# A change to a kernel

A Trainium2 kernel in raw Bass. Each change is traced through the code before it is run; then its result is given, and at the end why.

## The inputs

The reference program's inputs, by name, type and shape:

~~~text
x: float32 [50000, 128]
src: int32 [25000]
dst: int32 [25000]
L0_gnn_W1: float32 [128, 256]
L0_gnn_b1: float32 [256]
L0_gnn_W2: float32 [256, 128]
L0_gnn_b2: float32 [128]
L1_gnn_W_msg: float32 [128, 128]
L1_gnn_b_msg: float32 [128]
L1_gnn_W_att: float32 [256, 1]
L1_gnn_b_att: float32 [1]
L1_gnn_W_ih: float32 [384, 128]
L1_gnn_b_ih: float32 [384]
L1_gnn_W_hh: float32 [384, 128]
L1_gnn_b_hh: float32 [384]
L1_gnn_gamma: float32 [128]
L1_gnn_beta: float32 [128]
~~~

## The kernel

This version passes the check below. Parts that the changes do not touch are left out, as marked.

~~~python
from contextlib import ExitStack
import concourse.bass as bass
import numpy as np
from concourse import mybir
N = 50000
E = 25000
D = 128
P = 128
J = 4
GN = J * P
NG = -(-N // GN)
NP = NG * GN
NT = NG * J
TAIL = N - (NG - 1) * GN
U = 4
KEPT = 54
FREE = NG - KEPT
HS = 7
HU = 2 * HS
ET = -(-E // P)
EP = ET * P
EL = EP + P
DM = D + 2
FAST_COLS = ((0, 172), (172, 170), (342, 170))
W = len(FAST_COLS)
WT = W * NG
WIDE = 2 * P
BACK = max(at - P * w for w, (at, n) in enumerate(FAST_COLS))
NOWHERE = 1000.0
PAD_DST = 65535
SKIP = 1 << 20
SURE = 1e30
LN_EPS = 1e-5
BN_EPS = 1e-5
ALU = mybir.AluOpType
ACT = mybir.ActivationFunctionType
AX_X = mybir.AxisListType.X
F32 = mybir.dt.float32
I32 = mybir.dt.int32
F16 = mybir.dt.float16
BF16 = mybir.dt.bfloat16
class Mode:
    def __init__(self, cols, wide, shifts, parts, landings):
        self.cols = cols
        self.wide, self.shifts, self.parts = wide, shifts, parts
        self.landings = landings
    def gathered(self, n, g):
        per_group = 16 * self.landings
        return g.dma(4, self.landings) + per_group * n * groups_of_slot(g.slot(4), 4)
SLOW = Mode([(P * j, P) for j in range(J)], P, [0] * J, [[(j, 0)] for j in range(J)], 1)
FAST = Mode(FAST_COLS, WIDE, [at - P * w for w, (at, n) in enumerate(FAST_COLS)],
            [[(w, P * (j - w)) for w in (j - 1, j) if 0 <= w < W] for j in range(J)], W)
class Group:
    def __init__(self, i, c, kept=None, unroll=U):
        self.i, self.c, self.unroll = i, c, unroll
        self.index = i * unroll + c
        self.fixed = isinstance(i, int)
        self.kept = self.index >= FREE if self.fixed else kept
    def slot(self, k):
        return self.c % k
    def done(self):
        return self.i * self.unroll + (self.c + 1)
    def freed(self, k):
        return self.i * self.unroll + (self.c + 1 - k)
    def pairs(self):
        return self.i * (self.unroll // 2) + (self.c + 1) // 2
    def dma(self, k, n=1):
        return self.i * (16 * n * (self.unroll // k)) + 16 * n * (self.c // k + 1)
    def dma_freed(self, k, n=1):
        return self.i * (16 * n * (self.unroll // k)) + 16 * n * (self.c // k)
def groups_of_slot(u, k):
    return len(range(u, NG, k))
def wait_all_dmas(eng, slots, n=1, groups=NG):
    for u, sem in enumerate(slots):
        eng.wait_ge(sem, 16 * n * len(range(u, groups, len(slots))))
def wait(eng, sem, value):
    if isinstance(value, int) and value <= 0:
        return
    eng.wait_ge(sem, value)
def in_register(eng, value):
    return value if isinstance(value, int) else eng.to_reg(value)
def run_pass(eng, step, lag, kept_only=False, unroll=U):
    def at(i, u, kept=None):
        def group_of(stage_lag):
            g = Group(i, u - stage_lag, kept, unroll)
            return None if g.fixed and not (FREE if kept_only else 0) <= g.index < NG else g
        return group_of
    first, border, last = -(-(lag + unroll) // unroll), FREE // unroll, NG // unroll
    if not kept_only:
        for t in range(first * unroll):
            step(at(t // unroll, t % unroll))
        with eng.Fori(first, border) as i:
            for u in range(unroll):
                step(at(i, u, False))
    for t in range(border * unroll, (border + first) * unroll):
        step(at(t // unroll, t % unroll))
    with eng.Fori(border + first, last) as i:
        for u in range(unroll):
            step(at(i, u, True))
    for t in range(last * unroll, NG + lag):
        step(at(t // unroll, t % unroll))
def build_gnn(nc, x, src, dst, w1, b1, w2, b2, wmsg, bmsg, watt, batt, wih, bih, whh, bhh, gamma, beta, out):
    ctx = ExitStack()
    with ctx:
        def sb(name, shape, dt=F32):
            return ctx.enter_context(nc.sbuf_tensor(name, shape, dt))
        def sem(name):
            return ctx.enter_context(nc.semaphore(name))
        def sems(name, k):
            return [sem(f"{name}{u}") for u in range(k)]
        XP = nc.dram_tensor("XP", [NG, P, J * D], F32).ap()
        G2 = nc.dram_tensor("G2", [NG, P, J * D], F32).ap()
        MT = nc.dram_tensor("MT", [NG, P, J * DM], F32).ap()
        SUM = nc.dram_tensor("SUM", [NG, P, J * D], F32).ap()
        SUMM = nc.dram_tensor("SUMM", [NG, P, J * DM], F32).ap()
        OWN = nc.dram_tensor("OWN", [NG, P, J * D], F32).ap()
        YT = nc.dram_tensor("YT", [NG, P, GN], F32).ap()
        HT = nc.dram_tensor("HT", [FREE, P, GN], F32).ap()
        HN = nc.dram_tensor("HN", [FREE, P, GN], F32).ap()
        AD = nc.dram_tensor("AD", [NG, J, P], F32).ap()
# ... lines 121 to 125 left out
        def group_of_table(table, g):
            return table[bass.ds(g.index, 1)].rearrange("a p n -> (a p) n")
        bank = [ctx.enter_context(nc.psum_tensor(f"bank{b}", [P, 512], F32)) for b in range(8)]
# ... lines 129 to 131 left out
        after = sb("after", [P, P])
# ... lines 133 to 135 left out
        w2_sb = sb("w2_sb", [P, 2, D])
# ... lines 137 to 147 left out
        ROWI = sb("ROWI", [P, WT], I32)
        LOC = sb("LOC", [P, J * NG])
        WD = sb("WD", [P, J * NG])
        DINV = sb("DINV", [P, NT])
        DSQ = sb("DSQ", [P, NT])
        slow_i = sb("slow_i", [P, 1], I32)
        def several(name, n, shape, dt=F32):
            return [sb(f"{name}{u}", shape, dt) for u in range(n)]
# ... lines 156 to 172 left out
        def two(name, shape, dt=F32):
            return [sb(f"{name}{u}", shape, dt) for u in range(2)]
# ... lines 175 to 194 left out
        keep = sb("keep", [P, KEPT * GN])
        def kept(g, at=0, n=GN):
            return keep[:, bass.ds((g.index - FREE) * GN + at, n)]
        spare = [tile[:].rearrange("p j d -> p (j d)") for tile in gath]
        spare_i = [rows.bitcast(I32) for rows in spare]
        dst_e, src_e = spare_i[0][:, 0:ET], spare_i[0][:, ET:2 * ET]
        hi_i, lo_i = spare_i[1][:, 0:ET], spare_i[1][:, ET:2 * ET]
        hi_f, lo_f = spare[2][:, 0:ET], spare[2][:, ET:2 * ET]
        deg = spare[3][:, 0:NT]
        win_one, win_q, win_run, win_deg = (tile[:, at:at + W * P].rearrange("p (w e) -> p w e", w=W)
                                            for tile in onehot for at in (0, W * P))
        first_steps = ExitStack()
        def early(name, shape, dt=F32):
            return first_steps.enter_context(nc.sbuf_tensor(name, shape, dt))
        oh_hi = early("oh_hi", [P, HS, NT], BF16)
        oh_lo = early("oh_lo", [P, HS, P], BF16)
        tile_h = early("tile_h", [P, NT], F16)
        root = early("root", [P, NT])
        t_a = early("t_a", [P, NT])
        t_b = early("t_b", [P, NT])
        bound_r = early("bound_r", [P, W, NG])
        bound_c = early("bound_c", [P, W])
        inside_c = early("inside_c", [P, W])
# ... lines 218 to 222 left out
        c_row = early("c_row", [P, W, ET], I32)
        c_rowf = early("c_rowf", [P, W, ET])
        c_less = early("c_less", [P, ET])
        start_i = early("start_i", [P, W], I32)
        win_src = early("win_src", [P, W, P], I32)
        win_dst = early("win_dst", [P, W, P], I32)
        win_t = early("win_t", [P, W, P], I32)
        win_u = early("win_u", [P, W, P], I32)
        win_sf = early("win_sf", [P, W, P])
        win_df = early("win_df", [P, W, P])
        win_ok = early("win_ok", [P, W, P])
        win_loc = early("win_loc", [P, W, P])
        win_eq = early("win_eq", [P, W + 1, P])
        win_wd = early("win_wd", [P, W, P])
        held = early("held", [P, 1])
        unsorted = early("unsorted", [P, 1])
        wih_sb = early("wih_sb", [P, 3 * D])
        wm_sb = early("wm_sb", [P, D])
        bm_row = early("bm_row", [P, D])
        wa_sb = early("wa_sb", [P, D])
        waT_sb = early("waT_sb", [P, D])
        first_steps.close()
        pages = several("page", 28, [P, J * DM])[::-1]
        def names(*counts):
            left = iter(pages)
            return [[next(left)[:, 0:GN] for _ in range(n)] for n in counts]
        s_x, s_o = names(4, 4)
        a_x, a_xb, a_s, a_T, a_h0, a_h1, a_g, a_r = names(4, 4, 2, 2, 2, 2, 4, 4)
# ... lines 251 to 258 left out
        consts = sem("consts")
        oh_ready = sem("oh_ready")
        oh_used = sem("oh_used")
# ... lines 262 to 281 left out
        a_oh, a_agg, a_xbs, a_scaled, a_trc, a_hid, a_relu, a_out, a_gs, a_rs = (
            sem("a_" + k) for k in "oh agg xb scaled trc hid relu out g r".split())
# ... lines 284 to 293 left out
        W_LOADS = 15
        CONSTS = 14
        ROUND = 16 * FREE // 4
        def general_clear(sp, n, table, width):
            flag = sp.value_load(slow_i[0:1, 0:1], min_val=0, max_val=1)
            with sp.If(flag > 0):
                with sp.Fori(0, NG) as g:
                    sp.dma_start(table[bass.ds(g, 1)].rearrange("a p n -> (a p) n"), zeros[:, 0:J * width])\
                      .then_inc(gen["clear"], 16)
# ... lines 303 to 324 left out
        def general_act(act, n):
            flag = act.value_load(slow_i[0:1, 0:1], min_val=0, max_val=1)
            with act.If(flag > 0):
                q = gen
                with act.Fori(0, ET) as t:
                    act.wait_ge(q["msg"], t + 1)
                    nc.scalar.activation(e_att[:, 1:2], e_att[:, 0:1], ACT.Sigmoid).then_inc(q["att"], 1)
        def general_tensor(pe, n, width):
            flag = pe.value_load(slow_i[0:1, 0:1], min_val=0, max_val=1)
            q = gen
            with pe.If(flag > 0):
                with pe.Fori(0, ET) as t:
                    pe.wait_ge(q["idx"], t + (n * ET + 1))
                    nc.tensor.transpose(bank[5][:, 0:P], e_col[:], ident[:]).then_inc(q["colT"], 1)
                    pe.wait_ge(q["same"], t + (n * ET + 1))
                    nc.tensor.matmul(bank[6][:, 0:width], e_same[:], e_msg[:, 0:width], start=True, stop=True).then_inc(q["prod"], 1)
# ... lines 341 to 394 left out
            def scale(group_of):
                if (g := group_of(0)) and not g.kept:
                    k = g.slot(4)
                    wait(sp, s_done, g.freed(4))
                    sp.dma_start(s_x[k], group_of_table(x, g)).then_inc(x_in[k], 16)
                if g := group_of(3):
                    k = g.slot(4)
                    done, half = in_register(sp, g.done()), in_register(sp, g.done() - FREE)
                    wait(sp, s_done, done)
                    if g.kept:
                        wait(sp, s_half, half)
                    sp.dma_start(group_of_table(XP, g), s_o[k]).then_inc(s_st[k], 16)
# ... lines 407 to 410 left out
            def conv(group_of):
                if (g := group_of(0)) and not g.kept:
                    k = g.slot(4)
                    wait(sp, a_xbs, g.freed(4))
                    wait(sp, a_scaled, g.freed(4))
                    sp.dma_start(a_x[k], group_of_table(x, g)).then_inc(x_in[k], 16)
                if g := group_of(6):
                    k = g.slot(4)
                    wait(sp, a_gs, g.done())
                    sp.dma_start(group_of_table(G2, g), a_g[k]).then_inc(a_st[k], 16)
                    wait(sp, a_rs, g.done())
                    sp.dma_start(group_of_table(OWN, g), a_r[k]).then_inc(a_st[k], 16)
# ... lines 423 to 471 left out
            def final(group_of):
                if g := group_of(0):
                    k = g.slot(4)
                    wait(sp, o_tr, g.freed(4))
                    if not g.kept:
                        wait(sp, o_q, g.freed(4))
                        sp.dma_start(o_h[k], group_of_table(HT, g)).then_inc(h_in[k], 16)
                    sp.dma_start(o_y[k], group_of_table(YT, g)).then_inc(o_iny[k], 16)
                if g := group_of(9):
                    k = g.slot(4)
                    wait(sp, o_oo, g.done())
                    sp.dma_start(group_of_table(out, g), o_o[k]).then_inc(o_st[k], 16)
# ... lines 484 to 486 left out
        def _(pool):
            exact = dict(allow_small_or_imprecise_dtypes=True)
            nc.gpsimd.iota(bound_c[:, 0:1], [[0, 1]], base=FAST_COLS[0][0], channel_multiplier=GN, **exact).then_inc(consts, 1)
            nc.gpsimd.iota(bound_c[:, 1:2], [[0, 1]], base=FAST_COLS[1][0], channel_multiplier=GN, **exact).then_inc(consts, 1)
            nc.gpsimd.iota(bound_c[:, 2:3], [[0, 1]], base=FAST_COLS[2][0], channel_multiplier=GN, **exact).then_inc(consts, 1)
            nc.gpsimd.iota(bound_r[:, 0, :], [[GN, NG]], base=FAST_COLS[0][0], channel_multiplier=0, **exact).then_inc(consts, 1)
            nc.gpsimd.iota(bound_r[:, 1, :], [[GN, NG]], base=FAST_COLS[1][0], channel_multiplier=0, **exact).then_inc(consts, 1)
            nc.gpsimd.iota(bound_r[:, 2, :], [[GN, NG]], base=FAST_COLS[2][0], channel_multiplier=0, **exact).then_inc(consts, 1)
            nc.gpsimd.iota(tile_h[:], [[1, NT]], base=0, channel_multiplier=0, **exact).then_inc(consts, 1)
            nc.gpsimd.memset(ones[:], 1.0).then_inc(consts, 1)
            nc.gpsimd.iota(iota_b[:], [[1, BACK + WIDE]], base=-BACK, channel_multiplier=0, **exact).then_inc(consts, 1)
            nc.gpsimd.iota(part_n[:], [[0, 1]], base=0, channel_multiplier=1, **exact).then_inc(consts, 1)
            nc.gpsimd.memset(win_one[:], 1.0).then_inc(consts, 1)
            for w, (at, n) in enumerate(FAST_COLS):
                last = nc.gpsimd.memset(inside_c[:, w:w + 1], float(n))
            last.then_inc(consts, 1)
            pool.wait_ge(consts, 12)
            nc.gpsimd.affine_select(out=ident[:], in_=ones[:], compare_op=ALU.is_equal, fill=0.0, base=0,
                                    pattern=[[-1, P]], channel_multiplier=1).then_inc(consts, 1)
            nc.gpsimd.affine_select(out=after[:], in_=ones[:], compare_op=ALU.is_gt, fill=0.0, base=0,
                                    pattern=[[-1, P]], channel_multiplier=1).then_inc(consts, 1)
            pool.wait_ge(coarse, 3)
            for w in range(W):
                nc.gpsimd.indirect_dma_start(c_row[0:NG, w, :], None, dst[0:EP].rearrange("(a b) -> a b", b=ET),
                                             bass.IndirectOffsetOnAxis(ap=coarse_i[0:NG, w:w + 1], axis=0)).then_inc(c_rows, 16)
            pool.wait_ge(starts_sb, 1)
            for arr, win in ((src, win_src), (dst, win_dst)):
                flat = arr.rearrange("(a b) -> a b", b=1)
                for w in range(W):
                    nc.gpsimd.indirect_dma_start(win[0:NG, w, :], None, flat,
                                                 bass.IndirectOffsetOnAxis(ap=start_i[0:NG, w:w + 1], axis=0)).then_inc(windows, 16)
            def gathers(n, rows, sums, width, used_rows):
                last_row = pool.to_reg(NP - 1)
                flag = pool.value_load(slow_i[0:1, 0:1], min_val=0, max_val=1)
                with pool.If(flag < 1):
                    for index in range(NG):
# ... lines 523 to 525 left out
                        for w in range(W):
                            at = w * NG + index
                            nc.gpsimd.indirect_dma_start(gath[k][:, w, 0:width], None, rows,
                                                         bass.IndirectOffsetOnAxis(ap=ROWI[:, at:at + 1], axis=0),
                                                         bounds_check=last_row, oob_is_err=False).then_inc(landed[k], 16)
                    for u in range(4):
                        pool.wait_ge(landed[u], 16 * FAST.landings * (n + 1) * groups_of_slot(u, 4))
                with pool.If(flag > 0):
                    for index in range(NG):
# ... lines 535 to 537 left out
                        nc.gpsimd.dma_start(gath[k][:, :, 0:width],
                                            sums[index].rearrange("p (j d) -> p j d", d=width)).then_inc(landed[k], 16)
                    for u in range(4):
                        pool.wait_ge(landed[u], 16 * SLOW.landings * (n + 1) * groups_of_slot(u, 4))
# ... lines 542 to 546 left out
            general_pool(pool, 1, g2_rows, sum_rows, D)
            pool.wait_ge(a_agg, NG)
            gathers(1, g2_rows, SUM, D, n_agg)
            wait_all_dmas(pool, n_yst)
# ... lines 551 to 555 left out
        def _(act):
# ... lines 557 to 561 left out
            def scale(group_of):
                if g := group_of(0):
# ... lines 564 to 568 left out
                    if g.kept:
                        wait(act, s_half, g.freed(4) - FREE)
                    nc.scalar.activation(scl[k][:], DINV[:, bass.ds(g.index * J, J)], ACT.Copy).then_inc(s_dd, 1)
                    if not g.kept:
                        wait(act, x_in[k], g.dma(4))
# ... lines 574 to 577 left out
                        last = nc.scalar.activation(s_o[k][:, own], kept(g, j * D, D) if g.kept else s_x[k][:, own],
                                                    ACT.Copy, scale=scl[k][:, j:j + 1])
                    last.then_inc(s_done, 1)
            run_pass(act, scale, 0)
            wait_all_dmas(act, s_st)
            def conv(group_of):
                if g := group_of(3):
                    k = g.slot(2)
                    wait(act, a_out, g.freed(2))
                    wait(act, a_hid, g.done())
                    for h, rows in enumerate((a_h0, a_h1)):
                        last = nc.scalar.activation(rows[k], bank[2 + 2 * k + h][:], ACT.Relu, bias=b1_sb[:, h:h + 1])
                    last.then_inc(a_relu, 1)
                if g := group_of(2):
                    k = g.slot(2)
                    wait(act, a_agg, g.done())
                    wait(act, a_hid, g.freed(2))
                    nc.scalar.activation(a_T[k], bank[k][:], ACT.Copy).then_inc(a_trc, 1)
                if g := group_of(0):
                    k = g.slot(2)
                    if not g.kept:
                        wait(act, x_in[g.slot(4)], g.dma(4) + ROUND)
                    wait(act, a_agg, g.freed(2))
                    for j in range(J):
                        own = slice(j * D, (j + 1) * D)
                        last = nc.scalar.activation(a_s[k][:, own], kept(g, j * D, D) if g.kept else a_x[g.slot(4)][:, own],
                                                    ACT.Copy, scale=DSQ[:, bass.ds(g.index * J + j, 1)])
                    last.then_inc(a_scaled, 1)
            run_pass(act, conv, 3)
            wait_all_dmas(act, a_st, 2)
            def norm(group_of):
# ... lines 609 to 620 left out
                if g := group_of(4):
# ... lines 622 to 624 left out
                    wait(act, n_mm, g.freed(4))
                    nc.scalar.activation(n_T[k], bank[2 + g.slot(2)][:], ACT.Copy).then_inc(n_trc, 1)
                if g := group_of(6):
                    k = g.slot(4)
                    wait(act, n_hn, g.done())
                    if not g.kept:
                        wait(act, h_st[k], g.dma_freed(4))
                    nc.scalar.activation(kept(g) if g.kept else n_h[k], bank[6 + g.slot(2)][:], ACT.Copy).then_inc(n_hk, 1)
                if g := group_of(7):
                    k = g.slot(4)
                    wait(act, n_adt, g.done())
                    wait(act, n_mst[g.slot(8)], g.dma_freed(8, 2))
                    nc.scalar.activation(ad_row[g.slot(8)], bank[5][0:J, 0:P], ACT.Copy).then_inc(n_ad, 1)
            run_pass(act, norm, 7, unroll=8)
            wait_all_dmas(act, n_yst)
# ... lines 640 to 642 left out
            def gru(group_of, mode):
# ... lines 644 to 671 left out
                if g := group_of(5):
# ... lines 673 to 676 left out
                    nc.scalar.activation(c_sq[:, 0:n], kept(g, 0, n) if g.kept else c_h[k], ACT.Square,
                                         accum_out=hsq[:, bass.ds(g.index, 1)]).then_inc(c_sqs, 1)
            act.wait_ge(bn_ok, 1)
            flag = act.value_load(slow_i[0:1, 0:1], min_val=0, max_val=1)
# ... lines 681 to 688 left out
            def final(group_of):
                if (g := group_of(3)) and g.c % 2:
                    k = g.slot(8) // 2
                    wait(act, o_var, g.pairs())
                    nc.scalar.activation(p_q[k][:], p_v[k][:], ACT.Sqrt, bias=eps_sb[:, 0:1], scale=1.0 / D).then_inc(o_root, 1)
                if g := group_of(6):
                    k = g.slot(4)
                    wait(act, o_rs, Group(g.i, g.c // 2 * 2 + 1, unroll=8).pairs())
                    wait(act, o_st[k], g.dma_freed(4))
                    for j in range(J):
# ... lines 699 to 704 left out
        def _(dve):
            count = [0]
            def link(ins):
                count[0] += 1
                ins.then_inc(dchain, 1)
                dve.wait_ge(dchain, count[0])
# ... lines 711 to 713 left out
            dve.wait_ge(loaded, 32)
            link(nc.vector.tensor_copy(last_f[:], dst_e[:, ET - 1:ET]))
            dve.wait_ge(consts, 6)
            nc.vector.tensor_scalar(ended[:], bound_r[:], last_f[:, 0:1], None, ALU.is_gt).then_inc(coarse, 1)
            nc.vector.tensor_scalar(hi_i[:], dst_e[:], 7, None, ALU.logical_shift_right)
            link(nc.vector.tensor_scalar(lo_i[:], dst_e[:], P - 1, None, ALU.bitwise_and))
            nc.vector.tensor_copy(hi_f[:], hi_i[:])
            link(nc.vector.tensor_copy(lo_f[:], lo_i[:]))
            dve.wait_ge(consts, CONSTS)
            def one_hots(i):
                for c in range(HU):
                    if c % 2 == 0:
                        wait(dve, oh_used, i * HU + (c + 2 - HS))
                    s = c % HS
                    nc.vector.tensor_scalar(oh_hi[:, s, :], tile_h[:], hi_f[:, bass.ds(i * HU + c, 1)], None, ALU.is_equal)
                    nc.vector.tensor_scalar(oh_lo[:, s, :], tile_h[:, 0:P], lo_f[:, bass.ds(i * HU + c, 1)], None, ALU.is_equal)\
                      .then_inc(oh_ready, 1)
            one_hots(0)
            q = slice(0, NG)
            dve.wait_ge(coarse, 2)
            nc.vector.tensor_scalar(coarse_f[q], bank[1][q, 0:W], float(P - 1), None, ALU.min)
            nc.vector.tensor_scalar(coarse_i[q], bank[1][q, 0:W], float(P - 1), None, ALU.min).then_inc(coarse, 1)
            one_hots(1)
            dve.wait_ge(c_rows, 16 * W)
            link(nc.vector.tensor_copy(c_rowf[q], c_row[q]))
            for w in range(W):
                link(nc.vector.scalar_tensor_tensor(c_less[q], c_rowf[q, w, :], bound_c[q, w:w + 1], ones[q, 0:1].to_broadcast([NG, ET]),
                                                    ALU.is_lt, ALU.mult, accum_out=fine[q, w:w + 1]))
            nc.vector.scalar_tensor_tensor(start_i[q], coarse_f[q], float(ET), fine[q], ALU.mult, ALU.add).then_inc(starts_sb, 1)
            with dve.Fori(2, ET // HU) as i:
                one_hots(i)
            dve.wait_ge(oh_used, ET)
            nc.vector.tensor_scalar(deg[:], bank[0][:, 0:NT], 1.0, None, ALU.add).then_inc(deg_plus, 1)
            dve.wait_ge(rooted, 1)
            dve.wait_ge(deg_plus, 1)
            link(nc.vector.reciprocal(DINV[:], root[:]))
            link(nc.vector.tensor_tensor(t_a[:], DINV[:], DINV[:], ALU.mult))
            link(nc.vector.tensor_tensor(t_b[:], t_a[:], deg[:], ALU.mult))
# ... lines 752 to 756 left out
            def table_row(to, of, tmp):
                link(nc.vector.tensor_scalar(to, of, P - 1, 2, ALU.bitwise_and, ALU.logical_shift_left))
                link(nc.vector.tensor_scalar(tmp, of, 7, J - 1, ALU.logical_shift_right, ALU.bitwise_and))
                link(nc.vector.tensor_tensor(to, to, tmp, ALU.bitwise_or))
                link(nc.vector.tensor_scalar(tmp, of, 9, 9, ALU.logical_shift_right, ALU.logical_shift_left))
                link(nc.vector.tensor_tensor(to, to, tmp, ALU.bitwise_or))
            def per_window(col):
                return col[q].unsqueeze(2).to_broadcast([NG, W, P])
            def in_one_row(t, first, last):
                return t[q].rearrange("p w e -> p (w e)")[:, first:last]
            link(nc.vector.tensor_copy(win_df[q], win_dst[q]))
# ... lines 768 to 780 left out
            link(nc.vector.tensor_tensor_scan(in_one_row(win_deg, 0, W * P)[:, ::-1], in_one_row(win_eq, 1, W * P + 1)[:, ::-1],
                                              in_one_row(win_run, 0, W * P)[:, ::-1], 0.0, ALU.mult, ALU.max))
            nc.vector.tensor_scalar(win_deg[q], win_deg[q], 1.0, None, ALU.add).then_inc(run_steps, 1)
            link(nc.vector.scalar_tensor_tensor(win_loc[q], win_loc[q], NOWHERE, win_ok[q], ALU.add, ALU.mult))
            link(nc.vector.tensor_scalar(win_loc[q], win_loc[q], -NOWHERE, None, ALU.add))
# ... lines 786 to 812 left out
            def edge_weights():
                dve.wait_ge(run_steps, 2)
                link(nc.vector.reciprocal(win_wd[q], win_q[q]))
                link(nc.vector.tensor_tensor(win_run[q], win_wd[q], win_wd[q], ALU.mult))
                link(nc.vector.tensor_tensor(win_run[q], win_run[q], win_deg[q], ALU.mult))
                link(nc.vector.tensor_scalar(win_run[q], win_run[q], -0.5, 1.5, ALU.mult, ALU.add))
                nc.vector.tensor_tensor(win_wd[q], win_wd[q], win_run[q], ALU.mult).then_inc(run_steps, 1)
                dve.wait_ge(run_steps, 4)
                link(nc.vector.tensor_copy(WD[:, 0:WT], bank[7][:, 0:WT]))
            def scale(group_of):
                if g := group_of(0):
                    k = g.slot(4)
                    if g.fixed and g.index == FREE + 2:
                        edge_weights()
                    wait(dve, s_dd, g.done())
                    wait(dve, s_st[k], g.dma_freed(4))
                    for j in range(3):
                        last = nc.vector.tensor_scalar(s_o[k][:, j * D:(j + 1) * D], kept(g, j * D, D),
                                                       scl[k][:, j:j + 1], None, ALU.mult)
                    last.then_inc(s_half, 1)
# ... lines 833 to 843 left out
            def by_tile(rows):
                return rows.rearrange("p (j d) -> p j d", j=J)
            def both_ways(step, lag, unroll=U):
                flag = dve.value_load(slow_i[0:1, 0:1], min_val=0, max_val=1)
                with dve.If(flag < 1):
                    run_pass(dve, lambda group_of: step(group_of, FAST), lag, unroll=unroll)
                with dve.If(flag > 0):
                    run_pass(dve, lambda group_of: step(group_of, SLOW), lag, unroll=unroll)
            def column(table, g, w):
                return table[:, bass.ds(g.index + w * NG, 1)]
            def conv(group_of, mode):
                if g := group_of(0):
                    wait(dve, a_agg, g.freed(2))
                    for w, (at, n) in enumerate(mode.cols):
                        last = nc.vector.tensor_scalar(onehot[g.slot(2)][:, at:at + n], iota_b[:, BACK:BACK + n],
                                                       column(LOC, g, w), column(WD, g, w), ALU.is_equal, ALU.mult)
                    last.then_inc(a_oh, 1)
                if g := group_of(4):
                    k = g.slot(4)
                    wait(dve, a_out, g.done())
                    wait(dve, a_st[k], g.dma_freed(4, 2))
                    nc.vector.tensor_tensor(by_tile(a_g[k]), by_tile(bank[6 + g.slot(2)][:]),
                                            DINV[:, bass.ds(g.index * J, J)].unsqueeze(2).to_broadcast([P, J, D]),
                                            ALU.mult).then_inc(a_gs, 1)
                if g := group_of(1):
                    k = g.slot(4)
                    if not g.kept:
                        wait(dve, x_in[k], g.dma(4) + ROUND)
                    wait(dve, a_rs, g.freed(4))
                    nc.vector.tensor_tensor(by_tile(a_xb[k]), by_tile(kept(g) if g.kept else a_x[k]), row_b2, ALU.add).then_inc(a_xbs, 1)
                if g := group_of(4):
                    k = g.slot(4)
                    wait(dve, a_xbs, g.done())
                    wait(dve, a_gs, g.done())
                    for j in range(J):
                        own = slice(j * D, (j + 1) * D)
                        last = nc.vector.scalar_tensor_tensor(a_r[k][:, own], a_g[k][:, own], DINV[:, bass.ds(g.index * J + j, 1)],
                                                              a_xb[k][:, own], ALU.mult, ALU.add)
                    last.then_inc(a_rs, 1)
# ... lines 883 to 909 left out
            def row_stats(g, rows_of, s6, used):
                k = g.slot(4)
                wait(dve, used, g.freed(4))
                for j in range(J):
                    last = nc.vector.bn_stats(st6[k][:, j, :], rows_of(j))
                last.then_inc(s6, 1)
# ... lines 916 to 995 left out
            def final(group_of):
# ... lines 997 to 1003 left out
                if g := group_of(2):
                    k = g.slot(4)
                    wait(dve, o_tr, g.done())
                    wait(dve, o_var, Group(g.i, g.c // 2 * 2 - 7, unroll=8).pairs())
                    for j in range(J):
                        last = nc.vector.bn_stats(pst6[g.slot(8) // 2][:, g.slot(2) * J + j, :], bank[g.slot(8)][:, j * D:(j + 1) * D])
# ... lines 1010 to 1015 left out
                if e:
                    k = e.slot(8) // 2
                    wait(dve, o_root, e.pairs())
                    nc.vector.reciprocal(p_r[k][:], p_q[k][:]).then_inc(o_dq, 1)
                if g:
# ... lines 1021 to 1029 left out
                if e:
                    k = e.slot(8) // 2
                    wait(dve, o_dq, e.pairs())
                    nc.vector.scalar_tensor_tensor(p_m[k][:], p_s[k][:], -0.5, p_r[k][:], ALU.mult, ALU.mult).then_inc(o_rs, 1)
                if g:
                    k = g.slot(8) // 2
                    wait(dve, o_sd, g.i * 8 + (g.c // 2 * 2 + 2))
                    nc.vector.scalar_tensor_tensor(p_v[k][:], p_d[k][:], D / 4.0, p_v[k][:], ALU.mult, ALU.add).then_inc(o_var, 1)
            run_pass(dve, final, 5, unroll=8)
        @block.tensor
        def _(pe):
            def count_edges(i, first, last):
                for c in range(HU):
                    pe.wait_ge(oh_ready, i * HU + (c + 1))
                    nc.tensor.matmul(bank[0][:, 0:NT], oh_lo[:, c % HS, :], oh_hi[:, c % HS, :], start=first and c == 0,
                                     stop=last and c == HU - 1, skip_group_check=True).then_inc(oh_used, 1)
            pe.wait_ge(coarse, 1)
            pe.wait_ge(consts, CONSTS)
            for w in range(W):
                last = nc.tensor.matmul(bank[1][0:NG, w:w + 1], ended[:, w, :], ones[:, 0:1], start=True, stop=True)
            last.then_inc(coarse, 1)
            count_edges(0, True, False)
            with pe.Fori(1, ET // HU - 1) as i:
                count_edges(i, False, False)
            count_edges(ET // HU - 1, False, True)
            pe.wait_ge(w_loaded, 16 * W_LOADS)
            nc.tensor.matmul(bank[6][:, 0:3 * D], ones[:], whh_sb[:], start=True, stop=True)
            nc.tensor.matmul(bank[7][:, 0:D], ones[:], wm_sb[:], start=True, stop=True)
            nc.tensor.matmul(bank[7][:, D:D + 2], ones[:], watt_sb[:], start=True, stop=True).then_inc(fold_steps, 1)
            pe.wait_ge(held_steps, 1)
            nc.tensor.matmul(bank[5][:, 0:1], ones[0:NG, :], held[0:NG, :], start=True, stop=True).then_inc(held_steps, 1)
            pe.wait_ge(windows_f, 1)
            for win, b in ((win_sf, 3), (win_loc, 4)):
# ... lines 1063 to 1065 left out
            pe.wait_ge(fold_steps, 2)
            nc.tensor.transpose(bank[1][:, 0:D], wa_sb[:], ident[:]).then_inc(fold_steps, 1)
            pe.wait_ge(fold_steps, 4)
            nc.tensor.matmul(bank[6][:, 0:3 * D], waT_sb[:], wih_sb[:], start=True, stop=True).then_inc(fold_steps, 1)
            pe.wait_ge(run_steps, 3)
            for w in range(W):
# ... lines 1072 to 1076 left out
            def both_ways(step, lag, unroll=U):
                flag = pe.value_load(slow_i[0:1, 0:1], min_val=0, max_val=1)
                with pe.If(flag < 1):
                    run_pass(pe, lambda group_of: step(group_of, FAST), lag, unroll=unroll)
                with pe.If(flag > 0):
                    run_pass(pe, lambda group_of: step(group_of, SLOW), lag, unroll=unroll)
            def conv(group_of, mode):
                if g := group_of(3):
                    k = g.slot(2)
                    wait(pe, a_relu, g.done())
                    wait(pe, a_gs, g.freed(2))
                    for j in range(J):
                        for h, rows in enumerate((a_h0, a_h1)):
                            last = nc.tensor.matmul(bank[6 + k][:, j * D:(j + 1) * D], rows[k][:, j * P:(j + 1) * P],
                                                    w2_sb[:, h, :], start=(h == 0), stop=(h == 1))
                    last.then_inc(a_out, 1)
                if g := group_of(1):
                    k = g.slot(2)
                    wait(pe, a_scaled, g.done())
                    wait(pe, a_trc, g.freed(2))
                    for j in range(J):
                        nc.tensor.matmul(bank[k][:, j * P:(j + 1) * P], a_s[k][:, j * D:(j + 1) * D], ident[:], is_transpose=True,
                                         start=(j == 0), stop=False, skip_group_check=True)
                    wait(pe, a_oh, g.done())
                    wait(pe, landed[g.slot(4)], mode.gathered(0, g))
                    for w, (at, n) in enumerate(mode.cols):
                        last = nc.tensor.matmul(bank[k][:, at:at + n], gath[g.slot(4)][:, w, 0:D], onehot[k][:, at:at + n],
                                                start=False, stop=(w == len(mode.cols) - 1), skip_group_check=True)
                    last.then_inc(a_agg, 1)
                if g := group_of(2):
                    k = g.slot(2)
                    wait(pe, a_trc, g.done())
                    wait(pe, a_relu, g.freed(2))
                    for h in range(2):
                        last = nc.tensor.matmul(bank[2 + 2 * k + h][:], w1_sb[:, h * P:(h + 1) * P], a_T[k], start=True, stop=True)
                    last.then_inc(a_hid, 1)
            both_ways(conv, 3)
            pe.wait_ge(a_gs, NG)
            general_tensor(pe, 1, D)
            def norm(group_of, mode):
                if g := group_of(0):
                    k = g.slot(2)
                    wait(pe, n_zz, g.freed(2))
# ... lines 1120 to 1134 left out
                if g := group_of(7):
                    wait(pe, n_mc, g.done())
                    wait(pe, n_ad, g.done() - 1)
                    nc.tensor.matmul(bank[5][0:J, 0:P], n_m[g.slot(8)][:].rearrange("p (j d) -> p j d", d=DM)[:, :, D + 1:DM]
                                     .rearrange("p j a -> p (j a)"), ident[:], start=True, stop=True).then_inc(n_adt, 1)
                if g := group_of(5):
                    y = n_T[g.slot(4)]
                    wait(pe, n_trc, g.done())
                    wait(pe, n_hk, g.freed(2))
                    nc.tensor.matmul(bank[6 + g.slot(2)][:], whh_sb[:, 2 * D:3 * D], y, start=True, stop=True).then_inc(n_hn, 1)
                    wait(pe, n_mc, g.done() - 1)
                    for j in range(J):
# ... lines 1147 to 1194 left out
_INS = ["x", "src", "dst", "W1", "b1", "W2", "b2", "W_msg", "b_msg", "W_att", "b_att", "W_ih", "b_ih", "W_hh", "b_hh", "gamma", "beta"]
def kernel(**inputs):
# ... lines 1197 to 1204 left out
    def columns(v):
        return np.ascontiguousarray(v.reshape(-1, P).T)
# ... lines 1207 to 1214 left out
    args = [nc.dram_tensor(f"in_{k}", arrays[k].shape, mybir.dt.from_np(arrays[k].dtype), kind="ExternalInput").ap() for k in _INS]
    result = nc.dram_tensor("out_y", [NG, P, J * D], F32, kind="ExternalOutput").ap()
# ... lines 1217 to 1221 left out
~~~

## The check

Each version is built for the chip and then run in the instruction-level simulator with its race detector on. The run must end, and the outputs must be finite and agree with the reference within bounds. A version can fail by a data race, a semaphore race, a deadlock, NaN or inf, wrong values, a read of memory that it has not written, or a refusal by the build. The simulator fills memory that was never written with NaN and refuses most reads of bytes that still belong to an earlier tile. The race detector takes semaphore waits and drains, with what follows from them, as order. Queue order serves between TensorE's matmuls and transposes, except in the row-tile case below; on another engine it does not order a compute instruction's write after an earlier compute instruction's read, whatever the distance. It also counts as data races, when nothing orders them, two engines on one PSUM bank and 32-partition quadrant, reads included; two matmuls from different row tiles of one tiling mode into one bank and quadrant; and two Pool instructions in which different Q7 cores both read or both write the same 16 partitions, the cores being counted from each operand's start partition. A wait on an engine's compute instruction covers its earlier compute instructions. Most reads of SBUF or PSUM bytes last written under another tensor's name are refused, padding included.

## Change 1, to the kernel above

~~~diff
--- before.py
+++ after.py
@@ -15,9 +15,11 @@
 U = 4
 KEPT = 54
 FREE = NG - KEPT
-HS = 7
-HU = 2 * HS
+PAIRS = 4
+OH_SLOTS = 2
 ET = -(-E // P)
+BATCHES = ET // (2 * PAIRS)
+REST = ET // 2 - BATCHES * PAIRS
 EP = ET * P
 EL = EP + P
 DM = D + 2
@@ -199,16 +201,13 @@
         spare_i = [rows.bitcast(I32) for rows in spare]
         dst_e, src_e = spare_i[0][:, 0:ET], spare_i[0][:, ET:2 * ET]
         hi_i, lo_i = spare_i[1][:, 0:ET], spare_i[1][:, ET:2 * ET]
-        hi_f, lo_f = spare[2][:, 0:ET], spare[2][:, ET:2 * ET]
+        hi_f, lo_f = (rows.bitcast(F16)[:, 0:ET].rearrange("p (n b) -> p n b", b=2) for rows in (spare[2], spare[2][:, ET:]))
         deg = spare[3][:, 0:NT]
         win_one, win_q, win_run, win_deg = (tile[:, at:at + W * P].rearrange("p (w e) -> p w e", w=W)
                                             for tile in onehot for at in (0, W * P))
         first_steps = ExitStack()
         def early(name, shape, dt=F32):
             return first_steps.enter_context(nc.sbuf_tensor(name, shape, dt))
-        oh_hi = early("oh_hi", [P, HS, NT], BF16)
-        oh_lo = early("oh_lo", [P, HS, P], BF16)
-        tile_h = early("tile_h", [P, NT], F16)
         root = early("root", [P, NT])
         t_a = early("t_a", [P, NT])
         t_b = early("t_b", [P, NT])
@@ -239,8 +238,11 @@
         wih_sb = early("wih_sb", [P, 3 * D])
         wm_sb = early("wm_sb", [P, D])
         bm_row = early("bm_row", [P, D])
+        col_h = early("col_h", [P, NT, 2], F16)
         wa_sb = early("wa_sb", [P, D])
         waT_sb = early("waT_sb", [P, D])
+        oh_lo = early("oh_lo", [P, OH_SLOTS, PAIRS, P, 2], BF16)
+        oh_hi = early("oh_hi", [P, OH_SLOTS, PAIRS, NT, 2], BF16)
         first_steps.close()
         pages = several("page", 28, [P, J * DM])[::-1]
         def names(*counts):
@@ -492,7 +494,7 @@
             nc.gpsimd.iota(bound_r[:, 0, :], [[GN, NG]], base=FAST_COLS[0][0], channel_multiplier=0, **exact).then_inc(consts, 1)
             nc.gpsimd.iota(bound_r[:, 1, :], [[GN, NG]], base=FAST_COLS[1][0], channel_multiplier=0, **exact).then_inc(consts, 1)
             nc.gpsimd.iota(bound_r[:, 2, :], [[GN, NG]], base=FAST_COLS[2][0], channel_multiplier=0, **exact).then_inc(consts, 1)
-            nc.gpsimd.iota(tile_h[:], [[1, NT]], base=0, channel_multiplier=0, **exact).then_inc(consts, 1)
+            nc.gpsimd.iota(col_h[:], [[1, NT], [0, 2]], base=0, channel_multiplier=0, **exact).then_inc(consts, 1)
             nc.gpsimd.memset(ones[:], 1.0).then_inc(consts, 1)
             nc.gpsimd.iota(iota_b[:], [[1, BACK + WIDE]], base=-BACK, channel_multiplier=0, **exact).then_inc(consts, 1)
             nc.gpsimd.iota(part_n[:], [[0, 1]], base=0, channel_multiplier=1, **exact).then_inc(consts, 1)
@@ -581,6 +583,11 @@
             run_pass(act, scale, 0)
             wait_all_dmas(act, s_st)
             def conv(group_of):
+                if g := group_of(2):
+                    k = g.slot(2)
+                    wait(act, a_agg, g.done())
+                    wait(act, a_hid, g.freed(2))
+                    nc.scalar.activation(a_T[k], bank[k][:], ACT.Copy).then_inc(a_trc, 1)
                 if g := group_of(3):
                     k = g.slot(2)
                     wait(act, a_out, g.freed(2))
@@ -588,11 +595,6 @@
                     for h, rows in enumerate((a_h0, a_h1)):
                         last = nc.scalar.activation(rows[k], bank[2 + 2 * k + h][:], ACT.Relu, bias=b1_sb[:, h:h + 1])
                     last.then_inc(a_relu, 1)
-                if g := group_of(2):
-                    k = g.slot(2)
-                    wait(act, a_agg, g.done())
-                    wait(act, a_hid, g.freed(2))
-                    nc.scalar.activation(a_T[k], bank[k][:], ACT.Copy).then_inc(a_trc, 1)
                 if g := group_of(0):
                     k = g.slot(2)
                     if not g.kept:
@@ -717,32 +719,33 @@
             nc.vector.tensor_scalar(ended[:], bound_r[:], last_f[:, 0:1], None, ALU.is_gt).then_inc(coarse, 1)
             nc.vector.tensor_scalar(hi_i[:], dst_e[:], 7, None, ALU.logical_shift_right)
             link(nc.vector.tensor_scalar(lo_i[:], dst_e[:], P - 1, None, ALU.bitwise_and))
-            nc.vector.tensor_copy(hi_f[:], hi_i[:])
-            link(nc.vector.tensor_copy(lo_f[:], lo_i[:]))
+            nc.vector.tensor_copy(hi_f.rearrange("p n b -> p (n b)"), hi_i[:])
+            link(nc.vector.tensor_copy(lo_f.rearrange("p n b -> p (n b)"), lo_i[:]))
             dve.wait_ge(consts, CONSTS)
-            def one_hots(i):
-                for c in range(HU):
-                    if c % 2 == 0:
-                        wait(dve, oh_used, i * HU + (c + 2 - HS))
-                    s = c % HS
-                    nc.vector.tensor_scalar(oh_hi[:, s, :], tile_h[:], hi_f[:, bass.ds(i * HU + c, 1)], None, ALU.is_equal)
-                    nc.vector.tensor_scalar(oh_lo[:, s, :], tile_h[:, 0:P], lo_f[:, bass.ds(i * HU + c, 1)], None, ALU.is_equal)\
-                      .then_inc(oh_ready, 1)
+            def one_hots(n):
+                slot, at, pairs = n % OH_SLOTS, n * PAIRS, PAIRS if n < BATCHES else REST
+                wait(dve, oh_used, n + 1 - OH_SLOTS)
+                def one_hot_pairs(made, parts, width):
+                    return nc.vector.tensor_tensor(made[:, slot, 0:pairs], col_h[:, 0:width, :].unsqueeze(1).to_broadcast([P, pairs, width, 2]),
+                                                   parts[:, at:at + pairs, :].unsqueeze(2).to_broadcast([P, pairs, width, 2]), ALU.is_equal)
+                one_hot_pairs(oh_lo, lo_f, P)
+                one_hot_pairs(oh_hi, hi_f, NT).then_inc(oh_ready, 1)
             one_hots(0)
             q = slice(0, NG)
             dve.wait_ge(coarse, 2)
             nc.vector.tensor_scalar(coarse_f[q], bank[1][q, 0:W], float(P - 1), None, ALU.min)
             nc.vector.tensor_scalar(coarse_i[q], bank[1][q, 0:W], float(P - 1), None, ALU.min).then_inc(coarse, 1)
             one_hots(1)
+            one_hots(2)
             dve.wait_ge(c_rows, 16 * W)
             link(nc.vector.tensor_copy(c_rowf[q], c_row[q]))
             for w in range(W):
                 link(nc.vector.scalar_tensor_tensor(c_less[q], c_rowf[q, w, :], bound_c[q, w:w + 1], ones[q, 0:1].to_broadcast([NG, ET]),
                                                     ALU.is_lt, ALU.mult, accum_out=fine[q, w:w + 1]))
             nc.vector.scalar_tensor_tensor(start_i[q], coarse_f[q], float(ET), fine[q], ALU.mult, ALU.add).then_inc(starts_sb, 1)
-            with dve.Fori(2, ET // HU) as i:
-                one_hots(i)
-            dve.wait_ge(oh_used, ET)
+            for n in range(3, BATCHES + 1):
+                one_hots(n)
+            dve.wait_ge(oh_used, BATCHES + 1)
             nc.vector.tensor_scalar(deg[:], bank[0][:, 0:NT], 1.0, None, ALU.add).then_inc(deg_plus, 1)
             dve.wait_ge(rooted, 1)
             dve.wait_ge(deg_plus, 1)
@@ -1038,20 +1041,20 @@
             run_pass(dve, final, 5, unroll=8)
         @block.tensor
         def _(pe):
-            def count_edges(i, first, last):
-                for c in range(HU):
-                    pe.wait_ge(oh_ready, i * HU + (c + 1))
-                    nc.tensor.matmul(bank[0][:, 0:NT], oh_lo[:, c % HS, :], oh_hi[:, c % HS, :], start=first and c == 0,
-                                     stop=last and c == HU - 1, skip_group_check=True).then_inc(oh_used, 1)
             pe.wait_ge(coarse, 1)
             pe.wait_ge(consts, CONSTS)
             for w in range(W):
                 last = nc.tensor.matmul(bank[1][0:NG, w:w + 1], ended[:, w, :], ones[:, 0:1], start=True, stop=True)
             last.then_inc(coarse, 1)
-            count_edges(0, True, False)
-            with pe.Fori(1, ET // HU - 1) as i:
-                count_edges(i, False, False)
-            count_edges(ET // HU - 1, False, True)
+            for n in range(BATCHES + 1):
+                slot, pairs = n % OH_SLOTS, PAIRS if n < BATCHES else REST
+                pe.wait_ge(oh_ready, n + 1)
+                for b in range(pairs):
+                    for c in range(2):
+                        last = nc.tensor.matmul(bank[0][:, 0:NT], oh_lo[:, slot, b, :, c], oh_hi[:, slot, b, :, c],
+                                                start=n == 0 and b + c == 0, stop=n == BATCHES and b == pairs - 1 and c == 1,
+                                                skip_group_check=True)
+                last.then_inc(oh_used, 1)
             pe.wait_ge(w_loaded, 16 * W_LOADS)
             nc.tensor.matmul(bank[6][:, 0:3 * D], ones[:], whh_sb[:], start=True, stop=True)
             nc.tensor.matmul(bank[7][:, 0:D], ones[:], wm_sb[:], start=True, stop=True)
@@ -1081,15 +1084,6 @@
                 with pe.If(flag > 0):
                     run_pass(pe, lambda group_of: step(group_of, SLOW), lag, unroll=unroll)
             def conv(group_of, mode):
-                if g := group_of(3):
-                    k = g.slot(2)
-                    wait(pe, a_relu, g.done())
-                    wait(pe, a_gs, g.freed(2))
-                    for j in range(J):
-                        for h, rows in enumerate((a_h0, a_h1)):
-                            last = nc.tensor.matmul(bank[6 + k][:, j * D:(j + 1) * D], rows[k][:, j * P:(j + 1) * P],
-                                                    w2_sb[:, h, :], start=(h == 0), stop=(h == 1))
-                    last.then_inc(a_out, 1)
                 if g := group_of(1):
                     k = g.slot(2)
                     wait(pe, a_scaled, g.done())
@@ -1110,6 +1104,15 @@
                     for h in range(2):
                         last = nc.tensor.matmul(bank[2 + 2 * k + h][:], w1_sb[:, h * P:(h + 1) * P], a_T[k], start=True, stop=True)
                     last.then_inc(a_hid, 1)
+                if g := group_of(3):
+                    k = g.slot(2)
+                    wait(pe, a_relu, g.done())
+                    wait(pe, a_gs, g.freed(2))
+                    for j in range(J):
+                        for h, rows in enumerate((a_h0, a_h1)):
+                            last = nc.tensor.matmul(bank[6 + k][:, j * D:(j + 1) * D], rows[k][:, j * P:(j + 1) * P],
+                                                    w2_sb[:, h, :], start=(h == 0), stop=(h == 1))
+                    last.then_inc(a_out, 1)
             both_ways(conv, 3)
             pe.wait_ge(a_gs, NG)
             general_tensor(pe, 1, D)
~~~

### Trace

1. Diff in order.
   - Constants: `HS`, `HU` become `PAIRS=4`, `OH_SLOTS=2`, `BATCHES`, `REST`.
   - `hi_f`, `lo_f` become F16 views of `spare[2]`, shape [P,98,2].
   - Early `oh_hi`, `oh_lo`, `tile_h` leave the front of the `early` list. `col_h` enters after `bm_row`; larger `oh_lo`, `oh_hi` close the list.
   - Pool: the iota fills `col_h`.
   - ACT `conv`: the `a_T` copy (lag 2) goes before the Relu (lag 3).
   - DVE: casts to F16; `one_hots(n)` uses two `tensor_tensor` per batch; `oh_used`, `oh_ready` count batches.
   - PE: counting loop by batch and pair; in `conv`, the lag-3 block goes last.

2. Constants. NG = 98, NT = 392, FREE = 44, ET = 196. BATCHES = 196//8 = 24 and REST = 98−96 = 2. Batches 0..23 cover pairs 0..95, and batch 24 covers 96..97. That makes 196 columns.

3. F16 views. `spare[2]` bitcast gives 196 F16 values, bytes 0..391; the second view starts at byte 784, so they are disjoint. The high part is at most 65535>>7 = 511 and the low part at most 127, both exact in F16. `link` on the `lo_f` copy waits on an instruction after the `hi_f` copy, so both are covered before use.

4. `col_h`. One iota with one `consts` increment replaces another, so the count stays 14. Values reach 391, exact in F16. DVE reads it after `dve.wait_ge(consts, CONSTS)`. Closed.

5. Are the new `tensor_tensor` operands legal? The output is [P,pairs,width,2]; the inputs broadcast with step 0 over pairs or width. Each has three free dims, and the Trainium skill's DVE state page gives this form three 3-D patterns. F16 in and BF16 out are fine, and 0/1 is exact.

6. One-hot handshake. The wait is `oh_used >= n-1`. Batches 0 and 1 do not wait; n=2 waits 1 (batch 0, slot 0, consumed); n=13 waits 12 (batch 11, slot 1); n=24 waits 23 (batch 22). PE waits `oh_ready >= n+1`, on the `oh_hi` write, which covers the earlier `oh_lo` write. The final wait is 25. `one_hots(2)` needs PE batch 0, which needs `coarse` 1 and `consts` 14 only, so no cycle. Batch 24 writes and reads pairs 0:2 only.

7. Counting matmuls. `oh_lo[:, slot, b, :, c]` is [P,128] and `oh_hi[...]` is [P,392], both with step 2 elements. `start` is true only for n=0, b=c=0, and the same 392 columns accumulate in bank 0. Correct.

8. Does the `conv` reorder deadlock? In trip t, PE runs agg(t−1), hid(t−2), out(t−3). These need scaled(t−1) and trc(t−3) from ACT trip t−1, then trc(t−2) and relu(t−3) from ACT trip t. ACT trip t needs agg(t−2) and hid(t−3) from PE trip t−1, hid(t−4) and out(t−5) from PE trip t−2, and agg(t−2) for scaling. DVE trip t needs agg(t−2) and out(t−4) from PE trip t−1. Every edge among PE, ACT and DVE points backward or from ACT to PE in the same trip, so no cycle among them. Every slot wait (`a_trc`, `a_relu`, `a_gs`, `a_hid`, `a_out` freed) moved with its block, so reuse stays guarded.

9. Space under the aliases. `first_steps.close()` releases the early bytes, and 28 pages of 520·4 = 2080 B are laid over them. Reversed, `s_x[0..3]` are pages 27..24 and `s_o[0..3]` are pages 23..20. Page 24 starts at 24·2080 = 49920, page 20 at 41600.
   Early bytes in the new order: root, t_a, t_b 4704; bound_r 1176; bound_c, inside_c 24; subtotal 5904. Lines 218 to 222 are left out. Five used names have no printed allocation and fit there: `ended`, `last_f`, `coarse_f`, `coarse_i`, `fine`. `ended` takes `bound_r`'s shape and is multiplied with `ones`, so F32 is likely: 1176+4+36 = 1216, giving 7120.
   c_row and c_rowf 4704 → 11824; c_less 784 → 12608; start_i 12 → 12620; eight win arrays 12288 → 24908; win_eq 2048 → 26956; win_wd 1536 → 28492; held, unsorted 8 → 28500; wih_sb 1536, wm_sb and bm_row 1024 → 31060; col_h 1568 → 32628; wa_sb, waT_sb 1024 → 33652; oh_lo 4096 → 37748; oh_hi 2·4·392·2·2 = 12544 → 50292.
   This passes 49920 by 372 bytes, and alignment padding only adds. Before the change the end was 28500+8064+3584 = 40148, below 41600, so neither `s_x` nor `s_o` was aliased.

10. Is the overlap with `s_o` harmful? ACT writes `s_o` scaled by `DINV`, which DVE makes after `oh_used >= 25`. The arrays read later (`win_wd`) end far below 41600. That part closes through `DINV`.

11. Is the overlap with `s_x[3]` harmful? The shared bytes, about 49920..50291, are the tail of `oh_hi` slot 1, pair 3. DVE writes them at batches 1, 3, ..., 23 and PE reads them. SP writes `s_x[3]` for group 3: `wait(sp, s_done, g.freed(4))` with value 3+1−4 = 0 returns without waiting, then `sp.dma_start(s_x[k], ...)`. At t=3 this load precedes the first wait on `s_done`. So the four prefetch loads have no printed order after the counting. DVE's `oh_used` waits concern PE only, and nothing makes DVE wait for `x_in[3]` before its one-hot writes. The DMA write and DVE's `oh_hi` write touch the same bytes unordered. If the DMA lands first, `x` rows of group 3 are overwritten too. SP's prologue (within 341 to 394) is left out and could hold a wait, but the old layout needed none.

12. Weighing. Handshake, arithmetic, operands and `conv` order all close. The remaining fault is the `oh_hi` tail over the prefetched `s_x[3]`; it rests on the size of lines 218 to 222 (844 bytes suffice) and on no unseen SP wait. The forecast is a data race between the group 3 load and the one-hot writes; stale or refused bytes would come after that.

Verdict before the run: it fails with a data race (chance of passing: 36 in 100).

### Result

The version failed with a data race.

~~~text
RaceCondition: Single-core race (core 0)
WRITE(page24) without proper synchronization with prior op READ(oh_hi) which is PE instruction #130, but this WRITE is only synchronized with PE instructions through #0. The current op is SDMA packets on HWDGE queue of SP (qSPDynamicHW) engines 0,1,2,3,4,5,6,7,8,9,10,11,12,13,14,15 (#74 on engine 0).
Prior Instruction I-17439 :  PE Matmult out=[dt.float32@bank0_set:[[512, 128], [1, 392]]] in=[dt.bfloat16@oh_hi_set+5488:[[6272, 128], [2, 392]], dt.bfloat16@oh_lo_set+1792:[[2048, 128], [2, 128]]] start_tensor_calc=False stop_tensor_calc=False tile_size=(128, 128) tile_position=(0, 0) 
Current Instruction I-92 :  SP DMACopy out=[dt.float32@page24_set:[[520, 128], [1, 512]]] in=[dt.float32@in_x_set+196608:[[512, 128], [1, 512]]] queue=qSPDynamicHW mode=Copy oob_is_err=True cce_op=AluOpType.bypass single_packet=False ant_dge_precooked=True  update:S[x_in3]+=16
~~~

## Trying a fix

Steps 9 and 11 found it: `page24` is `s_x[3]`, and SP's I-92 writes it for `x_in3`; PE #130 reads `oh_hi` at 5488, slot 1, pair 3. A repair must end the early list below page 24; `col_h` fits where `deg` comes only after counting.

~~~diff
--- before.py
+++ after.py
@@ -204,4 +204,5 @@
         hi_f, lo_f = (rows.bitcast(F16)[:, 0:ET].rearrange("p (n b) -> p n b", b=2) for rows in (spare[2], spare[2][:, ET:]))
         deg = spare[3][:, 0:NT]
+        col_h = spare[3].bitcast(F16)[:, 0:2 * NT].rearrange("p (n b) -> p n b", b=2)
         win_one, win_q, win_run, win_deg = (tile[:, at:at + W * P].rearrange("p (w e) -> p w e", w=W)
                                             for tile in onehot for at in (0, W * P))
@@ -239,5 +240,4 @@
         wm_sb = early("wm_sb", [P, D])
         bm_row = early("bm_row", [P, D])
-        col_h = early("col_h", [P, NT, 2], F16)
         wa_sb = early("wa_sb", [P, D])
         waT_sb = early("waT_sb", [P, D])
~~~

The list ends 1568 bytes lower, likely at 48724 plus padding, below 49920, so the prefetches miss `oh_hi`. `deg` overwrites `col_h` only after `oh_used` reaches 25, which follows its last DVE read, and `consts` orders the iota before that. Remaining risks are a larger size in the hidden declarations, an unseen early use of `gath[3]`, or another race hidden so far. These seem smaller than the closed fault. Chance of passing: 82 in 100.

The patched version passed the check.

The run confirms that moving `col_h` into `spare[3]` ends the overlap with `page24`; it does not confirm the exact end of the list, a guess at left-out lines. The patched version was not run on a chip. The patch cures the fault and gives up no part of the change, though `col_h` now has to be dead before `deg`. "A repair must end the early list below page 24" is too strong: a wait in SP on `oh_used` before the group 3 load is another place, at the cost of that early load.

## Why change 1 failed

The deciding rule, from the check, is that a DMA write needs order, from semaphore waits or drains and what follows from them, against every other engine's reads and writes of the same bytes. The name under which those bytes were allocated does not matter. Before the change no wait was needed: the list ended near 40148, below page 20 at 41600, so no `s_x` page shared its bytes.

The result could be wrong on a chip too: the Trainium skill's overview calls unsynchronised access to the same memory a real hazard. `x` data could enter the counts, or later one-hot writes could spoil group 3's rows.

The trace in hindsight. The forecast was right. Step 9's sum and step 11's dropped wait decided it; the sums recount as written.
Step 12's "844 bytes suffice" is false by its own sum: 49076 + 844 = 49920, exactly page24's start, so more than 844 is needed, padding counted in.
Step 12 expects the load against "the one-hot writes"; the pair reported is the load against PE's read, which step 11 also mentions.
Step 9 rested on a guess for lines 218 to 222, and step 11 on no SP wait in 341 to 394; the message settles that the two overlap and that no such wait orders the load after PE's read, though not the exact 1216 B. Step 10's "closes through `DINV`" leans on left-out lines 557 to 561. In the patched version `oh_hi` still lies over `s_o` pages, ending at about 48724 against page 20's start at 41600, and the run passed, which bears the step out.
Step 6's "`coarse` 1 and `consts` 14 only" leaves out PE's wait for `oh_ready` 1; `one_hots(0)` meets it earlier, so there is still no cycle.
No second fault showed.

To carry over. When a change enlarges or reorders scratch tensors whose space is released and reallocated under new names, add up the new end in bytes and check that every access to the pages it now reaches, above all an early DMA load without a wait, is ordered against the scratch's reads and writes.
